# A change to a kernel

A Trainium2 kernel in raw Bass. Each change is traced through the code before it is run; then its result is given, and at the end why.

## The inputs

From the reference program:

~~~python
kernel_name = 'mk_adj_preln_d2_adj_512_1dd73d'
~~~

The reference program's inputs, by name, type and shape:

~~~text
x: float32 [128, 128, 512]
adj: float32 [128, 128, 128]
L0_gnn_W: float32 [8, 512, 64]
L0_gnn_b: float32 [8, 64]
L0_gnn_a_self: float32 [8, 64]
L0_gnn_a_neigh: float32 [8, 64]
L1_gnn_W1: float32 [1024, 512]
L1_gnn_b1: float32 [1024]
L1_gnn_gamma: float32 [1024]
L1_gnn_beta: float32 [1024]
L1_gnn_W2: float32 [512, 1024]
L1_gnn_b2: float32 [512]
~~~

## The kernel

This version passes the check below. Parts that the changes do not touch are left out, as marked.

~~~python
import concourse.bass as bass
from concourse import mybir
from contextlib import ExitStack
F32 = mybir.dt.float32
F32R = mybir.dt.float32r
ALU = mybir.AluOpType
ACT = mybir.ActivationFunctionType
X = mybir.AxisListType.X
P = 128
AHEAD = 3
UNROLL = 4
EPS = 1e-5
SLOPE = 0.2
NEG_BIG = -1e10
TINY = 1e-30
class Graph:
    def __init__(self, base, loop=None):
        self.base, self.loop = base, loop
    def plus(self, n):
        return Graph(self.base + n, self.loop)
    def within(self, total):
        return self.loop is not None or 0 <= self.base < total
    def slot(self, ring):
        return self.base % ring
    def has(self, back):
        return self.loop is not None or self.base >= back
    def count(self, back=0, per=1):
        n = (self.base + 1 - back) * per
        return n if self.loop is None else self.loop * (UNROLL * per) + n
# ... lines 30 to 38 stand in the diff
            turn(Graph(u, k))
    for t in range(1 + loops * UNROLL, total + 1):
        turn(Graph(t))
def gnn_two_layers(nc, x, adj2, W0T, b0, a_self, a_neigh, W1T, b1, gammaT, betaT, W2T, b2, out):
    NG, N, D = x.shape
    HEADS = a_self.shape[0]
    UN = D // HEADS
    DH = W1T.shape[1]
    DC, HC = D // P, DH // P
    HALF = 512
    HH = HEADS // 2
    CB = HC // 2
    UE = UN + 1
    HN = HEADS * N
    ctx = ExitStack()
    with ctx:
        def sb(name, shape, dt=F32):
            return ctx.enter_context(nc.sbuf_tensor(name, shape, dt))
# ... lines 57 to 63 stand in the diff
        ident = sb("ident", [P, P])
        ident_r = sb("ident_r", [P, P], F32R)
        ones = sb("ones", [P, P])
        halfpow = sb("halfpow", [P, 1])
        eps = sb("eps", [P, 1])
        b0_bc = sb("b0_bc", [P, D])
        b1_bc = sb("b1_bc", [P, DH])
        b2_bc = sb("b2_bc", [P, D])
        t_bc = sb("t_bc", [P, D])
        gamma_sb = sb("gamma_sb", [P, HC])
        beta_sb = sb("beta_sb", [P, HC])
        head_sel = sb("head_sel", [64, HEADS, N])
        lo_rows8 = sb("lo_rows8", [64, HEADS])
        lo_rows = sb("lo_rows", [64, 1])
        x_in = sb("x_in", [P, 4, D])
        adj_in = sb("adj_in", [P, 4, 2, N])
        inc = sb("inc", [P, 2, 2, N])
        mask = sb("mask", [P, N], F32R)
        cnt = sb("cnt", [P, 2])
        inv0 = sb("inv0", [P, 2])
        inv = sb("inv", [P, 4, 2])
        beT = sb("beT", [P, N])
        G = sb("G", [P, 4, N])
        st0 = sb("st0", [P, 6])
        st1 = sb("st1", [P, 6])
        st2 = sb("st2", [P, 2, 6])
        mv0 = sb("mv0", [P, 2])
        mv1 = sb("mv1", [P, 2])
        mv2 = sb("mv2", [P, 2])
        ve0, ve1, ve2 = sb("ve0", [P, 1]), sb("ve1", [P, 1]), sb("ve2", [P, 1])
# ... lines 94 to 103 stand in the diff
        att = sb("att", [P, HEADS, N])
        neg_max = sb("neg_max", [P, HEADS])
        attT = sb("attT", [P, HEADS, N])
        rden = sb("rden", [P, HEADS])
        o_sc = sb("o_sc", [P, D])
        x1 = sb("x1", [P, 2, D])
        h = sb("h", [P, 2, D])
        rest = sb("rest", [P, 2, D])
        hg_hi, hg_lo = sb("hg_hi", [P, D], F32R), sb("hg_lo", [P, D], F32R)
        r = sb("r", [P, DH])
        rT_hi, rT_lo = sb("rT_hi", [P, DH], F32R), sb("rT_lo", [P, DH], F32R)
        z = sb("z", [P, D])
        y = sb("y", [P, 2, D])
        def bank(name, n=1):
            return ctx.enter_context(nc.psum_tensor(name, [P, n * HALF], F32))
        p_w1a = bank("p_w1a")
        p_w1b = bank("p_w1b")
        p_att = bank("p_att", 2)
        p_ta = bank("p_ta")
# ... lines 123 to 132 stand in the diff
        s_out = [sem(f"s_out{i}") for i in range(2)]
# ... lines 134 to 147 stand in the diff
        s_w2, s_z, s_y, s_y_sb = (sem("s_" + n) for n in ("w2", "z", "y", "y_sb"))
# ... lines 149 to 163 stand in the diff
            def load(g):
                if g.has(4):
# ... lines 166 to 172 stand in the diff
                sp.dma_start(adj_in[:, s, :, :], adj2[bass.ds(n, 1), :, :, :].rearrange("a p t n -> p (a t) n")).then_inc(s_in[s], 16)
            def load_piece(n):
                if n >= 2:
                    sp.wait_ge(k_hi, n - 1)
                    sp.wait_ge(k_lo, n - 1)
                sp.dma_start(piece(n), PIECES[n][0]).then_inc(s_stage[n % 2], 16)
            def bc(v, n):
                return v.rearrange("(a n) -> a n", a=1).broadcast_to([P, n])
# ... lines 181 to 183 left out
            sp.dma_start(a_bc[:, 0, :], bc(a_self.rearrange("h u -> (h u)"), D)).then_inc(s_small, 16)
            sp.dma_start(a_bc[:, 1, :], bc(a_neigh.rearrange("h u -> (h u)"), D)).then_inc(s_small, 16)
            sp.dma_start(b0_bc[:, :], bc(b0.rearrange("h u -> (h u)"), D)).then_inc(s_small, 16)
            sp.dma_start(b1_bc[:, :], bc(b1, DH)).then_inc(s_small, 16)
            sp.dma_start(b2_bc[:, :], bc(b2, D)).then_inc(s_small, 16)
            sp.dma_start(gamma_sb[:, :], gammaT).then_inc(s_small, 16)
            sp.dma_start(beta_sb[:, :], betaT).then_inc(s_small, 16)
# ... lines 191 to 195 left out
            def turn(t):
                g = t.plus(-1)
                if g.within(NG):
                    sp.wait_ge(s_y_sb, g.count())
                    n = g.base if g.loop is None else g.loop * UNROLL + g.base
                    sp.dma_start(out[bass.ds(n, 1), :, :].rearrange("a p d -> p (a d)"), y[:, g.slot(2), :]).then_inc(s_out[g.slot(2)], 16)
# ... lines 202 to 205 left out
            for i in range(2):
                sp.wait_ge(s_out[i], 16 * (NG // 2))
        @block.gpsimd
        def _(pool):
            nc.gpsimd.memset(ones[:, :], 1.0).then_inc(k_ones, 1)
            nc.gpsimd.memset(ident[:, :], 0.0).then_inc(k_ones, 1)
            nc.gpsimd.memset(head_sel[:, :, :], 0.0).then_inc(k_ones, 1)
            nc.gpsimd.memset(lo_rows8[:, :], 0.0).then_inc(k_ones, 1)
            nc.gpsimd.memset(halfpow[:, :], -0.5).then_inc(k_ones, 1)
            nc.gpsimd.memset(eps[:, :], EPS).then_inc(k_ones, 1)
            nc.gpsimd.memset(feats[:, :, :, UN:UE], 1.0).then_inc(k_ones, 1)
            pool.wait_ge(k_ones, 7)
# ... lines 218 to 224 stand in the diff
                                        channel_multiplier=1).then_inc(k_ones, 1)
                done += 1
# ... lines 227 to 233 stand in the diff
            pool.wait_ge(k_const, 1)
            nc.gpsimd.tensor_copy(en_rhs[:, :, :], head_sel[:, :, :]).then_inc(k_const, 1)
            nc.gpsimd.tensor_copy(es_lhs[:, :], ones[0:64, :]).then_inc(k_const, 1)
            nc.gpsimd.tensor_copy(ident_r[:, :], ident[:, :]).then_inc(k_const, 1)
            pool.wait_ge(k_const, 4)
            def rstd(mv, ve, rs, s_mv, s_ve, s_rs, g, s_free):
                pool.wait_ge(s_mv, g.count())
                nc.gpsimd.tensor_tensor(ve[:, :], mv[:, 1:2], eps[:, :], ALU.add).then_inc(s_ve, 1)
                pool.wait_ge(s_ve, g.count())
                if g.has(1):
                    pool.wait_ge(s_free, g.count(1))
                nc.gpsimd.tensor_tensor(rs[:, :], ve[:, :], halfpow[:, :], ALU.pow).then_inc(s_rs, 1)
            def turn(t):
# ... lines 247 to 256 left out
                if g.within(NG):
# ... lines 258 to 262 left out
                    if g.has(1):
                        pool.wait_ge(s_scores, g.count(1))
                    nc.gpsimd.tensor_tensor(en_rhs[32:64, :, :],
                                            en_parts[32:64, :].unsqueeze(1).broadcast_to([32, HEADS, N]),
                                            head_sel[32:64, :, :], ALU.mult).then_inc(s_en_rhs, 1)
                    pool.wait_ge(s_en_rhs, g.count())
                    pool.wait_ge(s_inv, g.count())
                    if g.has(1):
                        pool.wait_ge(s_G, g.count(1))
                    nc.gpsimd.tensor_tensor(beT[:, :], inc[:, g.slot(2), 1, :],
                                            inv[:, g.slot(4), 0:1].broadcast_to([P, N]), ALU.mult).then_inc(s_beT, 1)
                g = t.plus(1)
                if g.within(NG):
                    s = g.slot(2)
                    if g.has(2):
                        pool.wait_ge(s_y_sb, g.count(2))
                    pool.wait_ge(s_h, g.count())
                    pool.wait_ge(s_x1, g.count())
                    nc.gpsimd.tensor_tensor(rest[:, s, :], x1[:, s, :], h[:, s, :], ALU.add).then_inc(s_xh, 1)
                    if g.base == 0:
                        pool.wait_ge(s_small, SMALL * 16)
                    pool.wait_ge(s_xh, g.count())
                    nc.gpsimd.tensor_tensor(rest[:, s, :], rest[:, s, :], b2_bc[:, :], ALU.add).then_inc(s_rest, 1)
# ... lines 286 to 312 stand in the diff
                    for i in range(HEADS):
                        last = nc.scalar.activation(att[:, i, :], att[:, i, :], ACT.Exp, bias=neg_max[:, i:i + 1])
                    last.then_inc(s_exp, 1)
                g = t
                if g.within(NG):
                    act.wait_ge(s_pre, g.count(per=2) - 1)
                    nc.scalar.activation(r[:, 0:HALF], r[:, 0:HALF], ACT.Relu).then_inc(s_r, 1)
                    act.wait_ge(s_rT, g.count(per=2) - 1)
                    if g.has(1):
                        act.wait_ge(s_w2, g.count(1))
                    nc.scalar.activation(rT_hi[:, 0:HALF], p_ta[:, :], ACT.Copy).then_inc(s_rT_hi, 1)
                g = t.plus(1)
                if g.within(NG):
                    act.wait_ge(s_attT, g.count())
                    if g.has(1):
                        act.wait_ge(s_o, g.count(1))
                    nc.scalar.activation(attT[:, :, :].rearrange("p h n -> p (h n)"), p_att[:, :],
                                         ACT.Copy).then_inc(s_attT_sb, 1)
                g = t
# ... lines 332 to 343 stand in the diff
                    nc.scalar.activation(rT_hi[:, HALF:DH], p_tb[:, :], ACT.Copy).then_inc(s_rT_hi, 1)
                g = t.plus(1)
                if g.within(NG):
                    act.wait_ge(s_nb1, g.count())
                    if g.has(2):
                        act.wait_ge(s_hg, g.count(2))
                        act.wait_ge(s_xh, g.count(2))
                    nc.scalar.activation(h[:, g.slot(2), :], x1[:, g.slot(2), :], ACT.Relu, bias=nb1[:, :],
                                         scale=rs1[:, :]).then_inc(s_h, 1)
                    act.wait_ge(s_hg, g.count())
                    if g.has(1):
                        act.wait_ge(s_w1, g.count(1, per=2))
                    nc.scalar.activation(hg_hi[:, :], p_w1b[:, :], ACT.Copy).then_inc(s_hg_hi, 1)
                g = t.plus(2)
                if g.within(NG):
                    act.wait_ge(s_scores, g.count())
                    if g.has(1):
                        act.wait_ge(s_attT, g.count(1))
                    nc.scalar.activation(att[:, :, :].rearrange("p h n -> p (h n)"), p_scores, ACT.Copy,
                                         scale=SLOPE).then_inc(s_sloped, 1)
                    act.wait_ge(s_G, g.count())
# ... lines 365 to 410 stand in the diff
                    att_flat = att[:, :, :].rearrange("p h n -> p (h n)")
                    dve.wait_ge(s_sloped, g.count())
                    nc.vector.tensor_tensor(att_flat, p_scores, att_flat, ALU.max).then_inc(s_leaky, 1)
                    dve.wait_ge(s_leaky, g.count())
                    nc.vector.reduce_max(neg_max[:, :], att[:, :, :], X, negate=True).then_inc(s_max, 1)
# ... lines 416 to 423 stand in the diff
                    if g.has(1):
                        dve.wait_ge(s_rT, g.count(1, per=2))
                    nc.vector.scalar_tensor_tensor(r[:, 0:HALF], p_w1a[:, :], inv[:, g.slot(4), 1:2],
                                                   b1_bc[:, 0:HALF], ALU.mult, ALU.add).then_inc(s_pre, 1)
                g = t.plus(-1)
                if g.within(NG):
                    dve.wait_ge(s_y, g.count())
                    dve.wait_ge(s_rest, g.count())
                    if g.has(2):
                        dve.wait_ge(s_out[g.slot(2)], g.plus(-2).uses(2, 16))
                    nc.vector.scalar_tensor_tensor(y[:, g.slot(2), :], p_tb[:, :], inv[:, g.slot(4), 1:2],
                                                   rest[:, g.slot(2), :], ALU.mult, ALU.add).then_inc(s_y_sb, 1)
                g = t
                if g.within(NG):
                    dve.wait_ge(s_r, g.count(per=2) - 1)
                    nc.vector.bn_stats(st2[:, 0, :], r[:, 0:HALF]).then_inc(s_stats2, 1)
                g = t.plus(3)
                if g.within(NG):
                    dve.wait_ge(s_in[g.slot(4)], g.uses(4, 32))
                    nc.vector.bn_stats(st0[:, :], x_in[:, g.slot(4), :]).then_inc(s_stats0, 1)
                    dve.wait_ge(s_stats0, g.count())
                g = t
                if g.within(NG):
                    dve.wait_ge(s_w1, g.count(per=2))
                    nc.vector.scalar_tensor_tensor(r[:, HALF:DH], p_w1b[:, :], inv[:, g.slot(4), 1:2],
                                                   b1_bc[:, HALF:DH], ALU.mult, ALU.add).then_inc(s_pre, 1)
# ... lines 450 to 461 stand in the diff
                    nc.vector.tensor_tensor(rT_lo[:, 0:HALF], p_ta[:, :], rT_hi[:, 0:HALF],
                                            ALU.subtract).then_inc(s_rT_lo, 1)
                    dve.wait_ge(s_r, g.count(per=2))
                    nc.vector.bn_stats(st2[:, 1, :], r[:, HALF:DH]).then_inc(s_stats2, 1)
# ... lines 466 to 484 stand in the diff
                    nc.vector.tensor_tensor(feats[:, g.slot(2), :, 0:UN],
                                            p_f[:, :].rearrange("p (h u) -> p h u", u=UN),
                                            b0_bc[:, :].rearrange("p (h u) -> p h u", u=UN),
                                            ALU.add).then_inc(s_feats_sb, 1)
                g = t.plus(1)
                if g.within(NG):
                    s = g.slot(2)
                    dve.wait_ge(s_o, g.count())
                    nc.vector.reciprocal(rden[:, :].rearrange("p (b h) -> p b h", b=2), p_o[:, :, :, UN]).then_inc(s_rden, 1)
                    dve.wait_ge(s_rden, g.count())
                    nc.vector.tensor_tensor(o_sc[:, :].rearrange("p (b h u) -> p b h u", b=2, u=UN),
                                            p_o[:, :, :, 0:UN],
                                            rden[:, :].rearrange("p (b h) -> p b h", b=2).unsqueeze(3).broadcast_to([P, 2, HH, UN]),
                                            ALU.mult).then_inc(s_osc, 1)
# ... lines 499 to 501 left out
                    nc.vector.scalar_tensor_tensor(x1[:, s, :], o_sc[:, :], 0.0, x_in[:, g.slot(4), :],
                                                   ALU.max, ALU.add).then_inc(s_x1, 1)
# ... lines 504 to 507 left out
                if g.within(NG):
                    dve.wait_ge(s_rT_hi, g.count(per=2))
                    nc.vector.tensor_tensor(rT_lo[:, HALF:DH], p_tb[:, :], rT_hi[:, HALF:DH],
                                            ALU.subtract).then_inc(s_rT_lo, 1)
                g = t.plus(1)
                if g.within(NG):
                    nc.vector.bn_aggr(mv1[:, :], st1[:, :]).then_inc(s_mv1, 1)
                    dve.wait_ge(s_rs1, g.count())
                    dve.wait_ge(s_mv1, g.count())
                    if g.has(1):
# ... lines 518 to 544 stand in the diff
                    dve.wait_ge(s_rs2, g.count())
                    if g.has(1):
                        dve.wait_ge(s_y, g.count(1))
                    nc.vector.scalar_tensor_tensor(z[:, :], p_w1a[:, :], rs2[:, :], t_bc[:, :],
                                                   ALU.mult, ALU.add).then_inc(s_z, 1)
                g = t.plus(1)
# ... lines 551 to 572 stand in the diff
                return mm(dst, lo, w_hi, start=False, stop=final)
            def hidden(g, half, dst):
                for c in range(DC):
                    k = slice(c * P, (c + 1) * P)
                    n = slice(half * HALF, (half + 1) * HALF)
                    last = three(dst[:, :], hg_hi[:, k], hg_lo[:, k], W1_hi[:, c, n], W1_lo[:, c, n], c == 0, c == DC - 1)
                last.then_inc(s_w1, 1)
            def transposes(dst, src, s):
                for c in range(HALF // P):
                    last = nc.tensor.transpose(dst[:, c * P:(c + 1) * P], src[:, c * P:(c + 1) * P], ident[:, :])
                last.then_inc(s, 1)
            def turn(t):
# ... lines 585 to 592 left out
                if g.within(NG):
                    pe.wait_ge(s_exp, g.count())
                    for i in range(HEADS):
                        last = nc.tensor.transpose(p_att[:, i * N:(i + 1) * N], att[:, i, :], ident[:, :])
                    last.then_inc(s_attT, 1)
                g = t
                if g.within(NG):
                    pe.wait_ge(s_r, g.count(per=2) - 1)
                    if g.plus(2).within(NG):
                        pe.wait_ge(s_h0_lo, g.plus(2).count())
                    transposes(p_ta, r[:, 0:HALF], s_rT)
                g = t.plus(2)
                if g.within(NG):
# ... lines 606 to 618 stand in the diff
                    pe.wait_ge(s_attT_sb, g.count())
                    pe.wait_ge(s_feats_sb, g.count())
                    for i in range(HEADS):
                        last = mm(p_o[:, i // HH, i % HH, :], attT[:, i, :], feats[:, g.slot(2), i, :], start=True, stop=True)
                    last.then_inc(s_o, 1)
                g = t
                if g.within(NG):
                    pe.wait_ge(s_r, g.count(per=2))
# ... lines 627 to 643 stand in the diff
                        if c % CB == 0:
                            pe.wait_ge(s_rT_lo, g.count(per=2) - 1 + c // CB)
                        k = slice(c * P, (c + 1) * P)
                        last = three(p_w1a[:, :], rT_hi[:, k], rT_lo[:, k], W2_hi[:, c, :], W2_lo[:, c, :], c == 0, c == HC - 1)
                    last.then_inc(s_w2, 1)
                g = t.plus(1)
                if g.within(NG):
                    pe.wait_ge(s_h, g.count())
                    pe.wait_ge(s_G_sb, g.count())
                    if g.has(1):
                        pe.wait_ge(s_pre, g.count(1, per=2))
                    for c in range(DC):
                        last = mm(p_w1b[:, c * P:(c + 1) * P], h[:, g.slot(2), c * P:(c + 1) * P], G[:, g.slot(4), :],
                                  start=True, stop=True)
                    last.then_inc(s_hg, 1)
                g = t.plus(2)
                if g.within(NG):
                    pe.wait_ge(s_en_rhs, g.count())
                    pe.wait_ge(s_es_lhs, g.count())
# ... lines 663 to 665 left out
                    for b in range(2):
                        dst = p_att[:, b * HALF:(b + 1) * HALF]
                        mm(dst, es_lhs[:, :], en_rhs[:, b * HH:(b + 1) * HH, :].rearrange("p h n -> p (h n)"),
                           start=True, stop=False)
                        last = mm(dst.rearrange("p (h n) -> p h n", n=N), ident_r[:, :],
                                  mask[:, :].unsqueeze(1).broadcast_to([P, HH, N]), start=False, stop=True)
                    last.then_inc(s_scores, 1)
                    pe.wait_ge(s_beT, g.count())
                    if g.has(1):
                        pe.wait_ge(s_G_sb, g.count(1))
                    mm(p_G, inc[:, g.slot(2), 1, :], beT[:, :], start=True, stop=True).then_inc(s_G, 1)
                g = t.plus(3)
                if g.within(NG):
                    pe.wait_ge(s_xn, g.count())
                    if t.within(NG):
                        pe.wait_ge(s_rT_lo, t.count(per=2) - 1)
                    elif g.has(1):
                        pe.wait_ge(s_h0_lo, g.count(1))
                    transposes(p_ta, xn, s_xnT)
                g = t
                if g.within(NG):
# ... lines 687 to 693 stand in the diff
    import numpy as np
    import concourse.bacc as bacc
    from concourse.bass_utils import run_bass_kernel_spmd
    adj = np.asarray(adj)
    f = np.asarray(L0_gnn_W).shape[1]
    laid = {
        "x": x,
        "adj2": np.stack([adj, adj.transpose(0, 2, 1)], axis=2),
        "W0T": np.asarray(L0_gnn_W).transpose(1, 0, 2).reshape(f, -1),
        "b0": L0_gnn_b, "a_self": L0_gnn_a_self, "a_neigh": L0_gnn_a_neigh,
        "W1T": np.asarray(L1_gnn_W1).T, "b1": L1_gnn_b1,
# ... lines 705 to 717 left out
~~~

## The check

Each version is built for the chip and then run in the instruction-level simulator with its race detector on. The run must end, and the outputs must be finite and agree with the reference within bounds. A version can fail by a data race, a semaphore race, a deadlock, NaN or inf, wrong values, a read of memory that it has not written, or a refusal by the build. The simulator fills memory that was never written with NaN and refuses most reads of bytes that still belong to an earlier tile.

## Change 1, to the kernel above

~~~diff
--- before.py
+++ after.py
@@ -30,9 +30,11 @@
     def uses(self, ring, per):
         n = (self.base // ring + 1) * per
         return n if self.loop is None else self.loop * (UNROLL // ring * per) + n
-def turns(eng, turn, total):
+def turns(eng, turn, total, before={}):
     loops = (total - AHEAD - 2) // UNROLL
     for t in range(-AHEAD, 1):
+        if t in before:
+            before[t]()
         turn(Graph(t))
     with eng.Fori(0, loops) as k:
         for u in range(1, UNROLL + 1):
@@ -57,7 +59,7 @@
         def sem(name):
             return ctx.enter_context(nc.semaphore(name))
         W0_hi, W0_lo = (sb(n, [P, DC, D], F32R) for n in ("W0_hi", "W0_lo"))
-        Wa_hi, Wa_lo = (sb(n, [P, DC, 64], F32R) for n in ("Wa_hi", "Wa_lo"))
+        Wa = sb("Wa", [P, DC, P], F32R)
         W1_hi, W1_lo = (sb(n, [P, DC, DH], F32R) for n in ("W1_hi", "W1_lo"))
         W2_hi, W2_lo = (sb(n, [P, HC, D], F32R) for n in ("W2_hi", "W2_lo"))
         stage = sb("stage", [P, 2, 4 * HALF])
@@ -94,10 +96,10 @@
         rs0, rs1, rs2 = sb("rs0", [P, 1]), sb("rs1", [P, 1]), sb("rs2", [P, 1])
         nb1 = sb("nb1", [P, 1])
         xn = sb("xn", [P, D])
-        h0_hi, h0_lo = sb("h0_hi", [P, D], F32R), sb("h0_lo", [P, D], F32R)
+        h0 = sb("h0", [P, DC, 2, N], F32R)
         feats = sb("feats", [P, 2, HEADS, UE])
-        e_sb = sb("e_sb", [P, 64])
         e_hi = sb("e_hi", [64, N], F32R)
+        e_rest = sb("e_rest", [64, N])
         en_parts = sb("en_parts", [64, N])
         es_lhs = sb("es_lhs", [64, N], F32R)
         en_rhs = sb("en_rhs", [64, HEADS, N], F32R)
@@ -123,10 +125,9 @@
         p_tb = bank("p_tb")
         p_f = bank("p_f")
         p_s = bank("p_s")
-        p_e = p_s[:, 0:64]
-        p_eT = p_s[0:64, 64:192]
-        p_cnt = p_s[:, 192:194]
-        p_G = p_s[:, 256:384]
+        p_e = p_s[:, 0:2 * N]
+        p_cnt = p_s[:, 2 * N:2 * N + 2]
+        p_G = p_s[:, 3 * N:4 * N]
         p_scores = p_att[:, :]
         p_o = p_att[:, :].rearrange("p (b c) -> p b c", b=2)[:, :, 0:HH * UE].rearrange("p b (h u) -> p b h u", u=UE)
         s_in = [sem(f"s_in{i}") for i in range(4)]
@@ -134,14 +135,14 @@
         s_small = sem("s_small")
         s_stage = [sem(f"s_stage{i}") for i in range(2)]
         k_hi, k_lo, k_const, k_ones = sem("k_hi"), sem("k_lo"), sem("k_const"), sem("k_ones")
-        k_wa, k_wa_hi, k_wa_lo, k_cols = sem("k_wa"), sem("k_wa_hi"), sem("k_wa_lo"), sem("k_cols")
+        k_wa, k_cols = sem("k_wa"), sem("k_cols")
         k_mean, k_mean_sb, k_cent, k_t, k_lorow = sem("k_mean"), sem("k_mean_sb"), sem("k_cent"), sem("k_t"), sem("k_lorow")
         s_stats0, s_mv0, s_ve0, s_rs0, s_xn, s_xnT = (sem("s_" + n) for n in ("stats0", "mv0", "ve0", "rs0", "xn", "xnT"))
-        s_h0_hi, s_h0_lo, s_feats, s_feats_sb, s_e_sb = (sem("s_" + n) for n in ("h0_hi", "h0_lo", "feats", "feats_sb", "e_sb"))
-        s_eT, s_e_hi, s_es_lhs, s_en_parts, s_en_rhs = (sem("s_" + n) for n in ("eT", "e_hi", "es_lhs", "en_parts", "en_rhs"))
+        s_h0_hi, s_h0_lo, s_feats, s_feats_sb = (sem("s_" + n) for n in ("h0_hi", "h0_lo", "feats", "feats_sb"))
+        s_e_hi, s_e_rest, s_es_lhs, s_en_parts, s_en_rhs = (sem("s_" + n) for n in ("e_hi", "e_rest", "es_lhs", "en_parts", "en_rhs"))
         s_mask, s_scores, s_sloped, s_leaky, s_max = (sem("s_" + n) for n in ("mask", "scores", "sloped", "leaky", "max"))
         s_exp, s_attT, s_attT_sb, s_o, s_rden, s_osc, s_x1 = (sem("s_" + n) for n in ("exp", "attT", "attT_sb", "o", "rden", "osc", "x1"))
-        s_inc, s_cnt, s_cnt1, s_inv0, s_inv, s_beT, s_G, s_G_sb = (sem("s_" + n) for n in ("inc", "cnt", "cnt1", "inv0", "inv", "beT", "G", "G_sb"))
+        s_inc, s_e, s_cnt1, s_inv0, s_inv, s_beT, s_G, s_G_sb = (sem("s_" + n) for n in ("inc", "e", "cnt1", "inv0", "inv", "beT", "G", "G_sb"))
         s_stats1, s_mv1, s_ve1, s_rs1, s_nb1, s_h, s_xh, s_rest = (sem("s_" + n) for n in ("stats1", "mv1", "ve1", "rs1", "nb1", "h", "xh", "rest"))
         s_hg, s_hg_hi, s_hg_lo, s_w1, s_pre, s_r = (sem("s_" + n) for n in ("hg", "hg_hi", "hg_lo", "w1", "pre", "r"))
         s_stats2, s_mv2, s_ve2, s_rs2, s_rT, s_rT_hi, s_rT_lo = (sem("s_" + n) for n in ("stats2", "mv2", "ve2", "rs2", "rT", "rT_hi", "rT_lo"))
@@ -149,15 +150,16 @@
         block = ctx.enter_context(nc.Block())
         def piece(n):
             return stage[:, n % 2, :].rearrange("p (c n) -> p c n", c=4)
+        W0v, W1v, W2v = (w.rearrange("(c p) n -> p c n", p=P) for w in (W0T, W1T, W2T))
         PIECES = [
-            (W0T.rearrange("(c p) n -> p c n", p=P), W0_hi[:, :, :], W0_lo[:, :, :]),
-            (W1T.rearrange("(c p) n -> p c n", p=P)[:, :, 0:HALF], W1_hi[:, :, 0:HALF], W1_lo[:, :, 0:HALF]),
-            (W1T.rearrange("(c p) n -> p c n", p=P)[:, :, HALF:DH], W1_hi[:, :, HALF:DH], W1_lo[:, :, HALF:DH]),
-            (W2T.rearrange("(c p) n -> p c n", p=P)[:, 0:CB, :], W2_hi[:, 0:CB, :], W2_lo[:, 0:CB, :]),
-            (W2T.rearrange("(c p) n -> p c n", p=P)[:, CB:HC, :], W2_hi[:, CB:HC, :], W2_lo[:, CB:HC, :]),
+            (W0v, W0_hi[:, :, :], W0_lo[:, :, :]),
+            (W2v[:, 0:CB, :], W2_hi[:, 0:CB, :], W2_lo[:, 0:CB, :]),
+            (W2v[:, CB:HC, :], W2_hi[:, CB:HC, :], W2_lo[:, CB:HC, :]),
+            (W1v[:, :, 0:HALF], W1_hi[:, :, 0:HALF], W1_lo[:, :, 0:HALF]),
+            (W1v[:, :, HALF:DH], W1_hi[:, :, HALF:DH], W1_lo[:, :, HALF:DH]),
         ]
         SMALL = 7
-        wa_raw = r[:, 0:DC * 64].rearrange("p (c n) -> p c n", c=DC)
+        wa_raw = r[:, 0:2 * DC * HEADS].rearrange("p (a c n) -> p a c n", a=2, c=DC)
         prod = att[:, :, :].rearrange("p h n -> p (h n)")
         @block.sync
         def _(sp):
@@ -166,7 +168,7 @@
                     sp.wait_ge(s_x1, g.count(4))
                     sp.wait_ge(s_inc, g.count(4))
                     sp.wait_ge(s_mask, g.count(4))
-                    sp.wait_ge(s_cnt, g.count(4))
+                    sp.wait_ge(s_e, g.count(4))
                 s = g.slot(4)
                 n = g.base if g.loop is None else g.loop * UNROLL + g.base
                 sp.dma_start(x_in[:, s, :], x[bass.ds(n, 1), :, :].rearrange("a p d -> p (a d)")).then_inc(s_in[s], 16)
@@ -218,7 +220,7 @@
             nc.gpsimd.affine_select(out=ident[:, :], in_=ident[:, :], compare_op=ALU.not_equal, fill=1.0,
                                     base=0, pattern=[[-1, P]], channel_multiplier=1).then_inc(k_const, 1)
             done = 7
-            for first in (0, HEADS, 32, 32 + HEADS):
+            for first in (0, HEADS, 2 * HEADS, 32, 32 + HEADS, 32 + 2 * HEADS):
                 pool.wait_ge(k_ones, done)
                 nc.gpsimd.affine_select(out=head_sel[:, :, :], in_=head_sel[:, :, :], compare_op=ALU.not_equal,
                                         fill=1.0, base=-first, pattern=[[-1, HEADS], [0, N]],
@@ -227,7 +229,7 @@
                 if first in (HEADS, 32 + HEADS):
                     pool.wait_ge(k_ones, done)
                     nc.gpsimd.affine_select(out=lo_rows8[:, :], in_=lo_rows8[:, :], compare_op=ALU.not_equal,
-                                            fill=-1.0, base=-first, pattern=[[-1, HEADS]],
+                                            fill=1.0, base=-first, pattern=[[-1, HEADS]],
                                             channel_multiplier=1).then_inc(k_ones, 1)
                     done += 1
             pool.wait_ge(k_ones, done)
@@ -286,27 +288,30 @@
             turns(pool, turn, NG)
         @block.scalar
         def _(act):
-            for n, (_, hi, _) in enumerate(PIECES):
-                if n < 3:
+            def rounded(n):
+                if n in (1, 2):
+                    act.wait_ge(k_cent, n)
+                else:
                     act.wait_ge(s_stage[n % 2], 16 * (n // 2 + 1))
-                else:
-                    if n == 3:
-                        act.wait_ge(k_mean, 1)
-                        nc.scalar.activation(z[:, :], p_w1a[:, :], ACT.Copy, scale=1.0 / DH).then_inc(k_mean_sb, 1)
-                        act.wait_ge(k_t, 1)
-                        nc.scalar.activation(t_bc[:, :], p_w1b[:, :], ACT.Copy).then_inc(k_mean_sb, 1)
-                    act.wait_ge(k_cent, n - 2)
-                nc.scalar.activation(hi, piece(n), ACT.Copy).then_inc(k_hi, 1)
-                if n == 0:
-                    act.wait_ge(k_wa, 4)
-                    nc.scalar.activation(Wa_hi[:, :, :], wa_raw, ACT.Copy).then_inc(k_wa_hi, 1)
+                nc.scalar.activation(PIECES[n][1], piece(n), ACT.Copy).then_inc(k_hi, 1)
+            def setup_w2():
+                act.wait_ge(k_mean, 1)
+                nc.scalar.activation(z[:, :], p_w1a[:, :], ACT.Copy, scale=1.0 / DH).then_inc(k_mean_sb, 1)
+                act.wait_ge(k_t, 1)
+                nc.scalar.activation(t_bc[:, :], p_w1b[:, :], ACT.Copy).then_inc(k_mean_sb, 1)
+                rounded(1)
+                rounded(2)
+            def setup_w1():
+                rounded(3)
+                rounded(4)
+            rounded(0)
             def turn(t):
                 g = t.plus(2)
                 if g.within(NG):
                     act.wait_ge(s_xnT, g.count())
                     if g.has(1):
                         act.wait_ge(s_feats, g.count(1))
-                    nc.scalar.activation(h0_hi[:, :], p_ta[:, :], ACT.Relu).then_inc(s_h0_hi, 1)
+                    nc.scalar.activation(h0[:, :, 0, :], p_ta[:, :].rearrange("p (c n) -> p c n", n=N), ACT.Relu).then_inc(s_h0_hi, 1)
                 g = t.plus(1)
                 if g.within(NG):
                     act.wait_ge(s_max, g.count())
@@ -332,12 +337,6 @@
                 if g.within(NG):
                     act.wait_ge(s_pre, g.count(per=2))
                     nc.scalar.activation(r[:, HALF:DH], r[:, HALF:DH], ACT.Relu).then_inc(s_r, 1)
-                g = t.plus(2)
-                if g.within(NG):
-                    act.wait_ge(s_feats, g.count())
-                    if g.has(1):
-                        act.wait_ge(s_eT, g.count(1))
-                    nc.scalar.activation(e_sb[:, :], p_e, ACT.Copy).then_inc(s_e_sb, 1)
                 g = t
                 if g.within(NG):
                     act.wait_ge(s_rT, g.count(per=2))
@@ -365,46 +364,50 @@
                     if g.has(4):
                         act.wait_ge(s_y, g.count(4))
                     nc.scalar.activation(G[:, g.slot(4), :], p_G, ACT.Copy).then_inc(s_G_sb, 1)
-            turns(act, turn, NG)
+            turns(act, turn, NG, {-1: setup_w2, 0: setup_w1})
         @block.vector
         def _(dve):
-            nc.vector.memset(wa_raw, 0.0).then_inc(k_cols, 1)
-            dve.wait_ge(k_cols, 1)
+            nc.vector.memset(Wa[:, :, :].bitcast(F32), 0.0).then_inc(k_cols, 1)
             dve.wait_ge(s_stage[0], 16)
             dve.wait_ge(s_small, SMALL * 16)
             cols = 1
-            for a, first in ((0, 0), (1, 32)):
+            for a in range(2):
                 for c in range(DC):
-                    s = c % 2
-                    part = prod[:, s * D:(s + 1) * D]
+                    part = prod[:, c % 2 * D:(c % 2 + 1) * D]
                     nc.vector.tensor_tensor(part, piece(0)[:, c, :], y[:, a, :], ALU.mult).then_inc(k_cols, 1)
                     cols += 1
                     dve.wait_ge(k_cols, cols)
-                    nc.vector.reduce_sum(wa_raw[:, c, first:first + HEADS],
-                                         part.rearrange("p (h u) -> p h u", u=UN), X).then_inc(k_cols, 1)
+                    nc.vector.reduce_sum(wa_raw[:, a, c, :], part.rearrange("p (h u) -> p h u", u=UN), X).then_inc(k_cols, 1)
                     cols += 1
-                dve.wait_ge(k_cols, cols)
-                nc.vector.tensor_copy(wa_raw[:, :, first + HEADS:first + 2 * HEADS],
-                                      wa_raw[:, :, first:first + HEADS]).then_inc(k_wa, 2)
-            dve.wait_ge(k_wa, 4)
-            dve.wait_ge(k_wa_hi, 1)
-            nc.vector.tensor_tensor(Wa_lo[:, :, :], wa_raw, Wa_hi[:, :, :], ALU.subtract).then_inc(k_wa_lo, 1)
-            dve.wait_ge(k_ones, 13)
+            dve.wait_ge(k_cols, cols)
+            for a in range(2):
+                first = 32 * a
+                for i in range(2):
+                    nc.vector.tensor_copy(Wa[:, :, first + i * HEADS:first + (i + 1) * HEADS], wa_raw[:, a, :, :]).then_inc(k_wa, 1)
+                dve.wait_ge(k_wa, 3 * a + 2)
+                nc.vector.tensor_tensor(Wa[:, :, first + 2 * HEADS:first + 3 * HEADS], wa_raw[:, a, :, :],
+                                        Wa[:, :, first:first + HEADS], ALU.subtract).then_inc(k_wa, 1)
+            dve.wait_ge(k_ones, 15)
             nc.vector.reduce_sum(lo_rows[:, :], lo_rows8[:, :], X).then_inc(k_lorow, 1)
             dve.wait_ge(k_lorow, 1)
-            for n, (_, hi, lo) in enumerate(PIECES):
-                if n == 3:
-                    dve.wait_ge(k_mean_sb, 2)
-                    for m in (3, 4):
-                        for c in range(CB):
-                            g = nc.vector.scalar_tensor_tensor(
-                                piece(m)[:, c, :], piece(m)[:, c, :], gamma_sb[:, (m - 3) * CB + c:(m - 3) * CB + c + 1],
-                                z[:, :], ALU.mult, ALU.subtract)
-                            if c == CB - 1:
-                                g.then_inc(k_cent, 1)
-                    dve.wait_ge(k_cent, 2)
+            def rest_of(n):
                 dve.wait_ge(k_hi, n + 1)
-                nc.vector.tensor_tensor(lo, piece(n), hi, ALU.subtract).then_inc(k_lo, 1)
+                nc.vector.tensor_tensor(PIECES[n][2], piece(n), PIECES[n][1], ALU.subtract).then_inc(k_lo, 1)
+            def setup_w2():
+                dve.wait_ge(k_mean_sb, 2)
+                for m in range(2):
+                    for c in range(CB):
+                        last = nc.vector.scalar_tensor_tensor(
+                            piece(1 + m)[:, c, :], piece(1 + m)[:, c, :], gamma_sb[:, m * CB + c:m * CB + c + 1],
+                            z[:, :], ALU.mult, ALU.subtract)
+                    last.then_inc(k_cent, 1)
+                dve.wait_ge(k_cent, 2)
+                rest_of(1)
+                rest_of(2)
+            def setup_w1():
+                rest_of(3)
+                rest_of(4)
+            rest_of(0)
             def turn(t):
                 g = t.plus(1)
                 if g.within(NG):
@@ -416,8 +419,14 @@
                 g = t.plus(2)
                 if g.within(NG):
                     dve.wait_ge(s_h0_hi, g.count())
-                    nc.vector.scalar_tensor_tensor(h0_lo[:, :], p_ta[:, :], 0.0, h0_hi[:, :],
+                    nc.vector.scalar_tensor_tensor(h0[:, :, 1, :], p_ta[:, :].rearrange("p (c n) -> p c n", n=N), 0.0, h0[:, :, 0, :],
                                                    ALU.max, ALU.subtract).then_inc(s_h0_lo, 1)
+                    dve.wait_ge(s_in[g.slot(4)], g.uses(4, 32))
+                    if g.has(2):
+                        dve.wait_ge(s_G, g.count(2))
+                        dve.wait_ge(s_beT, g.count(2))
+                    nc.vector.tensor_scalar(inc[:, g.slot(2), :, :], adj_in[:, g.slot(4), :, :], 0.0, None,
+                                            ALU.not_equal).then_inc(s_inc, 1)
                 g = t
                 if g.within(NG):
                     dve.wait_ge(s_w1, g.count(per=2) - 1)
@@ -450,12 +459,6 @@
                 g = t.plus(3)
                 if g.within(NG):
                     nc.vector.bn_aggr(mv0[:, :], st0[:, :]).then_inc(s_mv0, 1)
-                    dve.wait_ge(s_rs0, g.count())
-                    dve.wait_ge(s_mv0, g.count())
-                    if g.has(1):
-                        dve.wait_ge(s_xnT, g.count(1))
-                    nc.vector.tensor_scalar(xn[:, :], x_in[:, g.slot(4), :], mv0[:, 0:1], rs0[:, :],
-                                            ALU.subtract, ALU.mult).then_inc(s_xn, 1)
                 g = t
                 if g.within(NG):
                     dve.wait_ge(s_rT_hi, g.count(per=2) - 1)
@@ -466,19 +469,43 @@
                     dve.wait_ge(s_stats2, g.count(per=2))
                 g = t.plus(2)
                 if g.within(NG):
-                    dve.wait_ge(s_in[g.slot(4)], g.uses(4, 32))
-                    if g.has(2):
-                        dve.wait_ge(s_G, g.count(2))
-                        dve.wait_ge(s_beT, g.count(2))
-                    nc.vector.tensor_scalar(inc[:, g.slot(2), :, :], adj_in[:, g.slot(4), :, :], 0.0, None,
-                                            ALU.not_equal).then_inc(s_inc, 1)
-                if t.within(NG):
-                    nc.vector.bn_aggr(mv2[:, :], st2[:, :, :].rearrange("p a b -> p (a b)")).then_inc(s_mv2, 1)
-                if g.within(NG):
                     if g.has(1):
                         dve.wait_ge(s_scores, g.count(1))
                     nc.vector.tensor_scalar(mask[:, :], adj_in[:, g.slot(4), 0, :], -1.0, -NEG_BIG / SLOPE,
                                             ALU.add, ALU.mult).then_inc(s_mask, 1)
+                if t.within(NG):
+                    nc.vector.bn_aggr(mv2[:, :], st2[:, :, :].rearrange("p a b -> p (a b)")).then_inc(s_mv2, 1)
+                g = t.plus(3)
+                if g.within(NG):
+                    dve.wait_ge(s_rs0, g.count())
+                    dve.wait_ge(s_mv0, g.count())
+                    if g.has(1):
+                        dve.wait_ge(s_xnT, g.count(1))
+                    nc.vector.tensor_scalar(xn[:, :], x_in[:, g.slot(4), :], mv0[:, 0:1], rs0[:, :],
+                                            ALU.subtract, ALU.mult).then_inc(s_xn, 1)
+                g = t.plus(2)
+                if g.within(NG):
+                    dve.wait_ge(s_e, g.count())
+                    nc.vector.tensor_copy(e_hi[:, :], p_e[0:64, 0:N]).then_inc(s_e_hi, 1)
+                    dve.wait_ge(s_e_hi, g.count())
+                    nc.vector.tensor_tensor(e_rest[:, :], p_e[0:64, N:2 * N], e_hi[:, :], ALU.subtract).then_inc(s_e_rest, 1)
+                    dve.wait_ge(s_e_rest, g.count())
+                    if g.has(1):
+                        dve.wait_ge(s_en_rhs, g.count(1))
+                    nc.vector.scalar_tensor_tensor(en_parts[32:64, :], e_rest[32:64, :], lo_rows[32:64, :], p_e[32:64, 0:N],
+                                                   ALU.mult, ALU.add).then_inc(s_en_parts, 1)
+                    if g.has(1):
+                        dve.wait_ge(s_scores, g.count(1))
+                    nc.vector.scalar_tensor_tensor(es_lhs[0:32, :], e_rest[0:32, :], lo_rows[0:32, :], p_e[0:32, 0:N],
+                                                   ALU.mult, ALU.add).then_inc(s_es_lhs, 1)
+                    nc.vector.tensor_scalar(cnt[:, :], p_cnt, TINY, None, ALU.max).then_inc(s_cnt1, 1)
+                    dve.wait_ge(s_cnt1, g.count())
+                    nc.vector.reciprocal(inv0[:, :], cnt[:, :]).then_inc(s_inv0, 1)
+                    dve.wait_ge(s_inv0, g.count())
+                    if g.has(4):
+                        dve.wait_ge(s_beT, g.count(4))
+                    nc.vector.scalar_tensor_tensor(inv[:, g.slot(4), :], p_cnt, 0.0, inv0[:, :],
+                                                   ALU.is_gt, ALU.mult).then_inc(s_inv, 1)
                     dve.wait_ge(s_feats, g.count())
                     if g.has(2):
                         dve.wait_ge(s_o, g.count(2))
@@ -518,27 +545,6 @@
                         dve.wait_ge(s_h, g.count(1))
                     nc.vector.tensor_scalar(nb1[:, :], mv1[:, 0:1], rs1[:, :], -1.0,
                                             ALU.mult, ALU.mult).then_inc(s_nb1, 1)
-                g = t.plus(2)
-                if g.within(NG):
-                    dve.wait_ge(s_eT, g.count())
-                    nc.vector.tensor_copy(e_hi[:, :], p_eT).then_inc(s_e_hi, 1)
-                    dve.wait_ge(s_e_hi, g.count())
-                    if g.has(1):
-                        dve.wait_ge(s_scores, g.count(1))
-                        dve.wait_ge(s_en_rhs, g.count(1))
-                    nc.vector.scalar_tensor_tensor(en_parts[32:64, :], e_hi[32:64, :], lo_rows[32:64, :], p_s[32:64, 64:192],
-                                                   ALU.mult, ALU.add).then_inc(s_en_parts, 1)
-                    nc.vector.scalar_tensor_tensor(es_lhs[0:32, :], e_hi[0:32, :], lo_rows[0:32, :], p_s[0:32, 64:192],
-                                                   ALU.mult, ALU.add).then_inc(s_es_lhs, 1)
-                    dve.wait_ge(s_cnt, g.count())
-                    nc.vector.tensor_scalar(cnt[:, :], p_cnt, TINY, None, ALU.max).then_inc(s_cnt1, 1)
-                    dve.wait_ge(s_cnt1, g.count())
-                    nc.vector.reciprocal(inv0[:, :], cnt[:, :]).then_inc(s_inv0, 1)
-                    dve.wait_ge(s_inv0, g.count())
-                    if g.has(4):
-                        dve.wait_ge(s_beT, g.count(4))
-                    nc.vector.scalar_tensor_tensor(inv[:, g.slot(4), :], p_cnt, 0.0, inv0[:, :],
-                                                   ALU.is_gt, ALU.mult).then_inc(s_inv, 1)
                 g = t
                 if g.within(NG):
                     dve.wait_ge(s_w2, g.count())
@@ -551,22 +557,24 @@
                 if g.within(NG):
                     dve.wait_ge(s_hg_hi, g.count())
                     nc.vector.tensor_tensor(hg_lo[:, :], p_w1b[:, :], hg_hi[:, :], ALU.subtract).then_inc(s_hg_lo, 1)
-            turns(dve, turn, NG)
+            turns(dve, turn, NG, {-1: setup_w2, 0: setup_w1})
         @block.tensor
         def _(pe):
             mm = nc.tensor.matmul
-            pe.wait_ge(s_small, SMALL * 16)
-            pe.wait_ge(s_stage[1], 32)
-            pe.wait_ge(s_stage[0], 48)
-            for vec, dst, s in ((gamma_sb, p_w1a, k_mean), (beta_sb, p_w1b, k_t)):
-                for c in range(HC):
-                    last = mm(dst[:, :], vec[:, c:c + 1].broadcast_to([P, P]), piece(3 + c // CB)[:, c % CB, :],
-                              start=c == 0, stop=c == HC - 1)
-                last.then_inc(s, 1)
             pe.wait_ge(k_const, 4)
-            pe.wait_ge(k_wa_lo, 1)
-            pe.wait_ge(k_lo, len(PIECES))
-            pe.wait_ge(k_mean_sb, 2)
+            pe.wait_ge(k_wa, 6)
+            pe.wait_ge(k_lo, 1)
+            def setup_w2():
+                pe.wait_ge(s_stage[1], 16)
+                pe.wait_ge(s_stage[0], 32)
+                for vec, dst, s in ((gamma_sb, p_w1a, k_mean), (beta_sb, p_w1b, k_t)):
+                    for c in range(HC):
+                        last = mm(dst[:, :], vec[:, c:c + 1].broadcast_to([P, P]), piece(1 + c // CB)[:, c % CB, :],
+                                  start=c == 0, stop=c == HC - 1)
+                    last.then_inc(s, 1)
+            def setup_done():
+                pe.wait_ge(k_lo, len(PIECES))
+                pe.wait_ge(k_mean_sb, 2)
             def three(dst, hi, lo, w_hi, w_lo, first, final):
                 mm(dst, hi, w_hi, start=first, stop=False)
                 mm(dst, hi, w_lo, start=False, stop=False)
@@ -606,13 +614,18 @@
                     pe.wait_ge(s_h0_lo, g.count())
                     if g.has(1):
                         pe.wait_ge(s_feats_sb, g.count(1))
-                        pe.wait_ge(s_e_sb, g.count(1))
+                        pe.wait_ge(s_es_lhs, g.count(1))
+                    pe.wait_ge(s_inc, g.count())
+                    if g.has(1):
+                        pe.wait_ge(s_inv, g.count(1))
+                        pe.wait_ge(s_G_sb, g.count(1))
+                    mm(p_cnt[:, 0:1], inc[:, g.slot(2), 0, :], ones[:, 0:1], start=True, stop=True)
+                    mm(p_cnt[:, 1:2], inc[:, g.slot(2), 1, :], adj_in[:, g.slot(4), 1, 0:1], start=True, stop=True)
                     for c in range(DC):
-                        k = slice(c * P, (c + 1) * P)
-                        three(p_f[:, :], h0_hi[:, k], h0_lo[:, k], W0_hi[:, c, :], W0_lo[:, c, :], c == 0, c == DC - 1)
+                        last = mm(p_e, Wa[:, c, :], h0[:, c, :, :].rearrange("p a n -> p (a n)"), start=c == 0, stop=c == DC - 1)
+                    last.then_inc(s_e, 1)
                     for c in range(DC):
-                        k = slice(c * P, (c + 1) * P)
-                        last = three(p_e, h0_hi[:, k], h0_lo[:, k], Wa_hi[:, c, :], Wa_lo[:, c, :], c == 0, c == DC - 1)
+                        last = three(p_f[:, :], h0[:, c, 0, :], h0[:, c, 1, :], W0_hi[:, c, :], W0_lo[:, c, :], c == 0, c == DC - 1)
                     last.then_inc(s_feats, 1)
                 g = t.plus(1)
                 if g.within(NG):
@@ -627,17 +640,6 @@
                     if g.has(1):
                         pe.wait_ge(s_y_sb, g.count(1))
                     transposes(p_tb, r[:, HALF:DH], s_rT)
-                g = t.plus(2)
-                if g.within(NG):
-                    pe.wait_ge(s_e_sb, g.count())
-                    if g.has(1):
-                        pe.wait_ge(s_es_lhs, g.count(1))
-                        pe.wait_ge(s_inv, g.count(1))
-                    pe.wait_ge(s_inc, g.count())
-                    mm(p_cnt[:, 0:1], inc[:, g.slot(2), 0, :], ones[:, 0:1], start=True, stop=True)
-                    mm(p_cnt[:, 1:2], inc[:, g.slot(2), 1, :], adj_in[:, g.slot(4), 1, 0:1], start=True,
-                       stop=True).then_inc(s_cnt, 1)
-                    nc.tensor.transpose(p_eT, e_sb[:, :], ident[:, :]).then_inc(s_eT, 1)
                 g = t
                 if g.within(NG):
                     for c in range(HC):
@@ -687,7 +689,7 @@
                     pe.wait_ge(s_z, g.count())
                     pe.wait_ge(s_rT_lo, g.count(per=2))
                     mm(p_tb[:, :], G[:, g.slot(4), :], z[:, :], start=True, stop=True).then_inc(s_y, 1)
-            turns(pe, turn, NG)
+            turns(pe, turn, NG, {-2: setup_w2, 0: setup_done})
 _INS = ["x", "adj2", "W0T", "b0", "a_self", "a_neigh", "W1T", "b1", "gammaT", "betaT", "W2T", "b2"]
 def kernel(x, adj, L0_gnn_W, L0_gnn_b, L0_gnn_a_self, L0_gnn_a_neigh, L1_gnn_W1, L1_gnn_b1, L1_gnn_gamma,
            L1_gnn_beta, L1_gnn_W2, L1_gnn_b2):
~~~

### Trace

**Step 1. Hunks in order.**
- `turns` gains `before`, called ahead of a prologue turn (t = -3..0).
- `Wa_hi`/`Wa_lo` become one `Wa` [P,4,128] F32R. `h0_hi`/`h0_lo` become `h0` [P,4,2,N]. `e_sb` goes and `e_rest` [64,N] comes.
- In bank `p_s`: `p_e` is columns 0:256, `p_cnt` 256:258, `p_G` 384:512. `p_eT` goes.
- Semaphores: `s_e`, `s_e_rest` come; `s_cnt`, `s_eT`, `s_e_sb`, `k_wa_hi`, `k_wa_lo` go.
- PIECES order becomes W0, W2a, W2b, W1a, W1b. `wa_raw` becomes [P,2,4,8] inside `r`.
- SP: `load` waits `s_e` in place of `s_cnt`.
- Pool: six `head_sel` bands; `lo_rows8` fill becomes +1.
- ACT: weight rounding is split over t = -1 and 0; `h0` hi copy; `e_sb` copy removed.
- DVE: Wa build, split setup, `inc` moved earlier, `xn` later, e/count block moved ahead of feats.
- PE: setup at t = -2 and 0; counts and e ahead of features; transpose block removed.

**Step 2. Pool counts.** 7 memsets, 6 `head_sel` selects and 2 `lo_rows8` selects give 15. DVE has `dve.wait_ge(k_ones, 15)`. Each select waits on `done` first, so the in-place rewrites are ordered.

**Step 3. Wa build.** The memset makes k_cols 1; the first product makes 2, and the wait for 2 covers both. Is `prod` reused too early? Product c=1 brings the count to 4 and is waited for; that includes reduce c=0 (3), so product c=2 may overwrite half 0. After 16 instructions cols = 17 is waited for. Copies give k_wa 1, 2; wait 2; subtract gives 3; copies 4, 5; wait 3*1+2=5; subtract 6. PE waits 6. The columns are 0-7 hi, 8-15 hi, 16-23 lo, and the same from 32; the rest are zero from the memset. The memset goes through an F32 bitcast of an F32R tensor; zero is exact in either form.

**Step 4. Is the arithmetic still the score?** `p_e` row block 0-7 holds Wa_hi·h0_hi in columns 0:N and Wa_hi·h0_lo in N:2N. Rows 16-23 hold Wa_lo·h0_hi. `e_rest` = columns N:2N minus rounded columns 0:N. `lo_rows` is 1 on rows 8-15 and 40-47 only. Thus `e_rest * lo_rows + p_e` gives: rows 0-7 hihi, rounded when written to F32R; rows 8-15 hihi - round(hihi) + hilo; rows 16-23 lohi. The sum is hihi + hilo + lohi. The new `2 * HEADS` bands of `head_sel` pick up the third block. For the neighbour side `en_parts` is F32 and the rounding occurs in `en_rhs`; head_sel factors are 0 or 1. The sign flip of the fill agrees with `e_rest` carrying minus e_hi. Values hold.

**Step 5. Operands.** Each DVE instruction on `p_e` has one PSUM tensor input. `e_rest[32:64]`, `lo_rows[32:64]` start in one quadrant. The matmul `mm(p_e, Wa[:, c, :], h0[:, c, :, :]...)` has 128 columns stationary and 256 moving, one bank. The view `(a n)` is contiguous. DVE and ACT write 4-byte data.

**Step 6. Bank `p_s`.** PE at t writes counts and e for g = t+2 after `s_es_lhs`, `s_inv`, `s_G_sb` of g-1, so the DVE reads of p_e and p_cnt and the ACT read of p_G are over. In one graph, p_G is written after `s_beT`, which follows Pool's wait on `s_inv`, the last DVE read of the bank. Could one start flag spoil another group? The Trainium skill's PSUM page says a first matmul clears the bits of the whole bank, not the data. The counts are single matmuls; the four e matmuls are consecutive; p_G starts later. No open sum is cleared.

**Step 7. Reuse in SBUF.** `h0` hi waits `s_feats` of g-1, which follows the e matmuls on PE; h0 lo follows through `s_h0_hi`. `e_hi`, `e_rest` of g follow `s_e` g, which follows `s_es_lhs` g-1. `en_parts` waits `s_en_rhs` g-1, `es_lhs` waits `s_scores` g-1. `inc` keeps its waits on `s_G` and `s_beT` of g-2. `adj_in` reload waits `s_inc`, `s_mask`, `s_e`; the count matmul precedes the e matmuls, and the tensor engine page says matmuls complete in program order.

**Step 8. Setup hand-offs.** PE lost its own wait on `s_small`, yet reads `gamma_sb`. DVE waits `SMALL * 16` before k_wa, and PE waits k_wa 6: closed. Mean matmuls wait `s_stage[1]` 16, `s_stage[0]` 32; piece 3 cannot arrive before k_hi and k_lo reach 2, so the counts are unambiguous. ACT rounds n=1,2 after k_cent 1,2; n=3 waits s_stage[1] 32, n=4 s_stage[0] 48. At t=-1 PE writes `p_w1b` for hg of graph 0; has ACT read t from it? PE waits `s_h`, which needs nb1 on DVE, which comes after DVE's `k_mean_sb` 2. Closed. W1 and W2 are first used at turn 0, behind `setup_done` k_lo 5. `prod` in `att` is overwritten by ACT at t=-2 only after `s_scores`, behind k_wa. The pool copy of `es_lhs` precedes DVE's write through k_const 4 and s_e.

**Step 9. Can the turns block?** In a middle turn t, DVE reaches `s_e` of t+2 after h0_lo, inc, first r half and xn of t+3. PE needs for it, among others, the s_r first half, s_h0_lo, s_inc, and items of t+1 from turn t-1: all earlier on DVE. xn waits `s_rs0`; mv0 and mv2 are already issued. Pool's `en_rhs` may sit behind the rstd of mv1, which DVE issues after e; DVE's e block waits only for `s_en_rhs` of g-1. ACT no longer waits for feats midway. At the last turns `within` drops the blocks consistently on all engines.

**Step 10. SP in the prologue.** DVE turns -3 and -2 now run before `setup_w2`, needing graphs 0 and 1 loaded, while piece 3 waits k_lo 2 from `setup_w2`. If SP placed piece 3 ahead of those loads, the engines would wait for ever. Lines 191-195 and 181-183, which fix that order, are left out; the printed lines do not show it.

**Step 11. Space.** Wa and h0 keep the old bytes; e_rest less e_sb adds 256 bytes per partition. Small.

**Step 12. Weighing.** No printed line yields a fault. The riskiest new access is the PE write of counts and e into `p_s` beside p_G, closed by `pe.wait_ge(s_G_sb, g.count(1))`. The remaining doubt is a hang from the unseen load order, with the bitcast memset a lesser one. A pass is forecast.

Verdict before the run: it passes the check (chance of passing: 75 in 100).

### Result

The version passed the check.

## Why change 1 passed

A near version failed with a data race:

~~~text
PsumBankConflict: PSUM bank conflict (core 0): DVE READ(p_s) and the earlier PE WRITE(p_s) both use PSUM bank 7, partitions 0-31, and nothing orders them: the earlier instruction is PE instruction #38 and engine DVE is only synchronized with PE instructions through #36.
Prior Instruction I-2211 :  PE Matmult out=[dt.float32@p_s_set+257:[[512, 128], [1, 1]]] in=[dt.float32@adj_in_set+128:[[1024, 128], [1, 1]], dt.float32@inc_set+128:[[512, 128], [1, 128]]] start_tensor_calc=True stop_tensor_calc=True tile_size=(128, 128) tile_position=(0, 0)  update:S[s_cnt]++1
[cut]
~~~

From that version to this one (the hunks that bear on the fault; 6 others are left out):

~~~diff
--- before.py
+++ after.py
@@ -470,18 +470,21 @@
                 g = t.plus(2)
                 if g.within(NG):
-                    dve.wait_ge(s_in[g.slot(4)], g.uses(4, 32))
-                    if g.has(2):
-                        dve.wait_ge(s_G, g.count(2))
-                        dve.wait_ge(s_beT, g.count(2))
-                    nc.vector.tensor_scalar(inc[:, g.slot(2), :, :], adj_in[:, g.slot(4), :, :], 0.0, None,
-                                            ALU.not_equal).then_inc(s_inc, 1)
-                if t.within(NG):
-                    nc.vector.bn_aggr(mv2[:, :], st2[:, :, :].rearrange("p a b -> p (a b)")).then_inc(s_mv2, 1)
-                if g.within(NG):
                     if g.has(1):
                         dve.wait_ge(s_scores, g.count(1))
                     nc.vector.tensor_scalar(mask[:, :], adj_in[:, g.slot(4), 0, :], -1.0, -NEG_BIG / SLOPE,
                                             ALU.add, ALU.mult).then_inc(s_mask, 1)
-                    dve.wait_ge(s_feats, g.count())
+                if t.within(NG):
+                    nc.vector.bn_aggr(mv2[:, :], st2[:, :, :].rearrange("p a b -> p (a b)")).then_inc(s_mv2, 1)
+                g = t.plus(3)
+                if g.within(NG):
+                    dve.wait_ge(s_rs0, g.count())
+                    dve.wait_ge(s_mv0, g.count())
+                    if g.has(1):
+                        dve.wait_ge(s_xnT, g.count(1))
+                    nc.vector.tensor_scalar(xn[:, :], x_in[:, g.slot(4), :], mv0[:, 0:1], rs0[:, :],
+                                            ALU.subtract, ALU.mult).then_inc(s_xn, 1)
+                g = t.plus(2)
+                if g.within(NG):
+                    dve.wait_ge(s_e, g.count())
                     nc.vector.tensor_copy(e_hi[:, :], p_e[0:64, 0:N]).then_inc(s_e_hi, 1)
                     dve.wait_ge(s_e_hi, g.count())
@@ -615,6 +616,13 @@
                         pe.wait_ge(s_feats_sb, g.count(1))
                         pe.wait_ge(s_es_lhs, g.count(1))
+                    pe.wait_ge(s_inc, g.count())
+                    if g.has(1):
+                        pe.wait_ge(s_inv, g.count(1))
+                        pe.wait_ge(s_G_sb, g.count(1))
+                    mm(p_cnt[:, 0:1], inc[:, g.slot(2), 0, :], ones[:, 0:1], start=True, stop=True)
+                    mm(p_cnt[:, 1:2], inc[:, g.slot(2), 1, :], adj_in[:, g.slot(4), 1, 0:1], start=True, stop=True)
                     for c in range(DC):
-                        mm(p_e, Wa[:, c, :], h0[:, c, :, :].rearrange("p a n -> p (a n)"), start=c == 0, stop=c == DC - 1)
+                        last = mm(p_e, Wa[:, c, :], h0[:, c, :, :].rearrange("p a n -> p (a n)"), start=c == 0, stop=c == DC - 1)
+                    last.then_inc(s_e, 1)
                     for c in range(DC):
                         last = three(p_f[:, :], h0[:, c, 0, :], h0[:, c, 1, :], W0_hi[:, c, :], W0_lo[:, c, :], c == 0, c == DC - 1)
@@ -633,12 +641,4 @@
                         pe.wait_ge(s_y_sb, g.count(1))
                     transposes(p_tb, r[:, HALF:DH], s_rT)
-                g = t.plus(2)
-                if g.within(NG):
-                    if g.has(1):
-                        pe.wait_ge(s_inv, g.count(1))
-                    pe.wait_ge(s_inc, g.count())
-                    mm(p_cnt[:, 0:1], inc[:, g.slot(2), 0, :], ones[:, 0:1], start=True, stop=True)
-                    mm(p_cnt[:, 1:2], inc[:, g.slot(2), 1, :], adj_in[:, g.slot(4), 1, 0:1], start=True,
-                       stop=True).then_inc(s_cnt, 1)
                 g = t
                 if g.within(NG):
~~~

The riskiest place is bank `p_s`, where PE writes `p_e` and `p_cnt` and DVE reads them. PE now issues both count matmuls, then the four `p_e` matmuls, and only the last of these carries `last.then_inc(s_e, 1)`. Matmuls complete in program order (Trainium skill, tensor engine page), so `dve.wait_ge(s_e, g.count())` covers every write to the bank so far. The next one, `p_G`, needs `s_beT`, which Pool gives after `s_inv`, after DVE's last read. The next graph's counts wait on `s_es_lhs`, `s_inv` and `s_G_sb`.

The near version let DVE read `p_e` after `dve.wait_ge(s_feats, g.count())`, while PE issued the counts after the feature matmuls. The message shows PE instruction #38, the write at `p_s_set+257` with `S[s_cnt]++1`, against a DVE read synchronised only through #36. The DVE instruction is not named; likely it is one of the `p_e` reads, such as the `e_hi` copy.

The deciding rule is per bank and quadrant, not per address: disjoint columns still conflict. The Trainium skill's PSUM page says so; the message names only bank 7 and partitions 0-31 and does not show which columns DVE read.

On a chip. No chip run of this version is shown, and a pass in the simulator leaves that open.

The trace in hindsight. The forecast was right. Step 6 decided it for PE writes after DVE reads; the other direction, `s_e` covering the counts before DVE's first read, was never stated, though the near version broke exactly there.

Step 9, "all earlier on DVE": `s_r` and `s_G_sb` are incremented by ACT. Step 9, "waits only for `s_en_rhs` of g-1": the block also waits on `s_e`, `s_scores` of g-1 and `s_beT` of g-4. Neither error makes a cycle.

Step 10 rested on left-out SP lines; the pass settles that order as free of deadlock. It also settles the bitcast memset of step 3 as accepted by the build. Recounted and sound: 15, 17 and 6 for `k_ones`, `k_cols`, `k_wa`, and the 256 added bytes.

To carry over. When several matmul results share a PSUM bank, check that the semaphore a reader waits on covers the last write to that bank, not just the write of the columns read, and that the next write waits for the readers.
